# A change to a kernel

A Trainium2 kernel in raw Bass. Each change is traced through the code before it is run; then its result is given, and at the end why.

## The kernel

This version passes the check below. Parts that the changes do not touch are left out, as marked.

~~~python
import concourse.bass as bass
from concourse import mybir
from contextlib import ExitStack
fp32 = mybir.dt.float32
bf16 = mybir.dt.bfloat16
i32 = mybir.dt.int32
ALU = mybir.AluOpType
ACT = mybir.ActivationFunctionType
AX = mybir.AxisListType
P = 128
D = 64
H = 4
C = H * D
K = 8
# ... lines 15 to 18 left out
GD = 8
GB = P // GD
GT = 3
REL = 12
# ... lines 23 to 28 stand in the diff
CODE = 1024
EXACT = 256
RANGE = 60.0
# ... lines 32 to 36 left out
class Sizes:
    def __init__(self, nodes, edges):
        self.N, self.E = nodes, edges
        self.NB = -(-nodes // (P * BC)) * BC
        self.HB = self.NB + 1
        self.NG = 2 * -(-edges // (2 * P * K))
# ... lines 43 to 48 left out
        first = self.NG // 2 // NR_BUF * NR_BUF
        self.groups = (first, self.NG - first)
# ... lines 51 to 56 left out
        self.GC = self.NB * GD
# ... lines 58 to 62 left out
    def up(self):
        self.n += 1
        return self.n
def span(a, w):
    return slice(a, a + w) if isinstance(a, int) else bass.ds(a, w)
def wait(eng, semaphore, value):
    if not isinstance(value, int) or value > 0:
        eng.wait_ge(semaphore, value)
def rounds(eng, n, emit, start=0):
    if n - start > 0:
        emit(start)
    if n - start > 2:
        with eng.Fori(start + 1, n - 1) as i:
            emit(i)
    if n - start > 1:
        emit(n - 1)
# ... lines 79 to 84 left out
def paired_parts(eng, counts, emit):
    first = 0
    for h, n in enumerate(counts):
        def two(i, first=first, h=h):
# ... lines 89 to 93 left out
def before(i, j, depth, width):
    return (j - depth, i + 1) if j >= depth else (j - depth + width, i)
# ... lines 96 to 99 left out
        ins = eng.activation(dist[:, k, :], iota, ACT.Abs, bias=minus(k))
# ... lines 101 to 103 left out
def gnn_kernel(nc, x, src, dst, ea, W, att, bias, gamma, beta, W1, b1, W2, b2, out):
    z = Sizes(x.shape[0], src.shape[0])
    NB, HB = z.NB, z.HB
# ... lines 107 to 112 left out
    def sb(ctx, name, shape, dt, side=None):
        return ctx.enter_context(nc.sbuf_tensor(own(name), shape, dt, side=side))
    def ps(ctx, name, shape, dt):
        return ctx.enter_context(nc.psum_tensor(own(name), shape, dt))
    def sem(ctx, name):
        if ctx not in stages:
            stages[ctx] = []
            ctx.callback(give_back, ctx)
        stages[ctx].append(nc.alloc_semaphore(own(name)))
        return stages[ctx][-1]
# ... lines 123 to 125 left out
    with top:
        m = {"x_in": x}
        m["rows"] = [nc.dram_tensor(f"rows{h}", (P * n, RW), fp32).ap() for h, n in enumerate(z.TTR)]
        m["rows_d"] = nc.dram_tensor("rows_d", (P * z.TTD, 2), fp32).ap()
# ... lines 130 to 136 stand in the diff
        m["io128"] = sb(top, "io128", [P, P], fp32)
        m["io128b"] = sb(top, "io128b", [P, P], bf16)
        m["pidx"] = sb(top, "pidx", [P, 1], fp32)
# ... lines 140 to 142 left out
        m["onesb"] = sb(top, "onesb", [P, P], bf16)
# ... lines 144 to 157 left out
            m["ioc"] = sb(lists, "ioc", [P, z.GC], fp16)
# ... lines 159 to 161 left out
            m["codes"] = sb(lists, "codes", [P, z.NR], fp32)
# ... lines 163 to 199 left out
def key_stage(nc, z, m, sb, ps, sem, x, src, dst):
    NB, HB, NG, T = z.NB, z.HB, z.NG, z.NG * K
    with ExitStack() as ctx:
        key = sb(ctx, "key", [P, 2, T], i32)
# ... lines 204 to 231 left out
        sided = sb(ctx, "sided", [P, T], bf16)
        cum = sb(ctx, "cum", [P, 2, HB], fp32)
        blank = sb(ctx, "blanktail", [P, 5 * UT, RW], fp32)
        flatb = sb(ctx, "flatb", [P, T], bf16)
# ... lines 236 to 239 left out
        third = sb(ctx, "third", [P, 1], i32)
        gone = sb(ctx, "gone", [1, 2, HB], fp32)
# ... lines 242 to 249 stand in the diff
        made = sem(ctx, "made")
        cleared = sem(ctx, "cleared")
# ... lines 252 to 272 left out
        body = (NG - 1) * P * K
        cut = z.groups[0] * K
        def load_keys(eng, to, a, base):
            full, tail = (z.rem - base) // K, (z.rem - base) % K
            eng.dma_start(to[:, 0:T - K].rearrange("p (g k) -> p g k", k=K),
                          a[base:base + body].rearrange("(g p k) -> p g k", p=P, k=K)).then_inc(loaded, 16)
# ... lines 279 to 282 left out
            if tail:
                eng.dma_start(to[full:full + 1, T - K:T - K + tail],
                              a[base + body + full * K:z.E].rearrange("(o k) -> o k", o=1)).then_inc(loaded, 16)
# ... lines 286 to 289 left out
        def _(eng):
# ... lines 291 to 293 left out
            eng.dma_start(flat[0:rows_flat, 0:T], rows).then_inc(flat_in, 16)
            eng.dma_start(flat[rows_flat:rows_flat + 1, 0:tail_flat], tail).then_inc(flat_in, 16)
            with nc.allow_non_contiguous_dma(reason="one number of each row"):
                eng.dma_start(flat[0:rows_flat - 1, T:T + 1], rows[1:rows_flat, 0:1]).then_inc(flat_in, 16)
                eng.dma_start(flat[rows_flat - 1:rows_flat, T:T + 1], tail[:, 0:1]).then_inc(flat_in, 16)
# ... lines 299 to 314 left out
        def _(eng):
# ... lines 316 to 326 left out
            eng.dma_start(m["pairs"][0:NG * P * K, :].rearrange("(g p k) c -> p g (k c)", p=P, k=K),
                          pair[:, :, :].rearrange("p (g k) c -> p g (k c)", k=K)).then_inc(pairs_out, 16)
# ... lines 329 to 331 left out
        def _(eng):
            eng.memset(key[:, :, :], NB * P).then_inc(cleared, 1)
            eng.memset(m["xn"][:, :, :], 0.0).then_inc(cleared, 1)
            eng.memset(none[:, :, :], -1.0).then_inc(cleared, 1)
# ... lines 336 to 350 left out
            eng.memset(m["onesb"][:, :], 1.0).then_inc(made, 1)
# ... lines 352 to 369 left out
        def _(eng):
            eng.wait_ge(made, 9)
            c = Count()
            eng.tensor_scalar(m["ident"][:, :], m["io128"][:, :], m["pidx"][:, 0:1], None,
                              ALU.is_equal).then_inc(v, c.up() and 1)
            eng.tensor_scalar(m["identb"][:, :], m["io128"][:, :], m["pidx"][:, 0:1], None,
                              ALU.is_equal).then_inc(v, c.up() and 1)
            eng.tensor_scalar(m["tri"][:, :], m["io128"][:, :], m["pidx"][:, 0:1], None,
                              ALU.is_gt).then_inc(v, c.up() and 1)
            for n, q in enumerate((0, P - 1)):
                eng.tensor_scalar(pick[:, n, :], m["onesf"][:, :], m["pidx"][:, 0:1], float(q), ALU.mult,
                                  ALU.is_equal).then_inc(v, c.up() and 1)
# ... lines 382 to 388 left out
            eng.tensor_scalar(lean[:, :], m["io128"][:, 0:HB], -1.0, 0.5, ALU.mult, ALU.add).then_inc(leaning, 1)
            eng.wait_ge(flat_in, 64)
            eng.tensor_scalar(flatl[:, :], flat[:, 0:T], EXACT - 1, None, ALU.bitwise_and).then_inc(v, c.up() and 1)
            eng.tensor_scalar(eighth[:, :], flat[:, 0:T], 3, None, ALU.arith_shift_right).then_inc(v, c.up() and 1)
# ... lines 393 to 395 left out
            eng.tensor_tensor(order[:, :], flat[:, 0:T], flat[:, 1:T + 1], ALU.is_gt).then_inc(v, c.up() and 1)
            eng.wait_ge(v, c.n)
            eng.tensor_reduce(disorder[:, :], order[:, :], AX.X, ALU.add).then_inc(v, c.up() and 1)
            eng.tensor_scalar(rel[:, :], eighth[:, :], base8[:, 0:1], None, ALU.subtract).then_inc(v, c.up() and 1)
            eng.tensor_scalar(from8[:, :], m["io128"][:, 0:REL], base8[:, 0:1], 1.0, ALU.add,
                              ALU.add).then_inc(v, c.up() and 1)
            eng.wait_ge(v, c.n)
            eng.tensor_scalar(from8[:, :], from8[:, :], float(CODE), None, ALU.mult).then_inc(v, c.up() and 1)
            eng.tensor_scalar(beyond[:, :], rel[:, T - 1:T], float(REL), None, ALU.is_ge).then_inc(v, c.up() and 1)
# ... lines 405 to 409 left out
            eng.tensor_tensor(each8[:, 1:REL], upto[:, 1:REL], upto[:, 0:REL - 1], ALU.subtract).then_inc(v, c.up() and 1)
# ... lines 411 to 415 left out
                eng.tensor_scalar(steps8[j % 2][:, :], m["codes"][:, :], from8[:, j:j + 1], each8[:, j:j + 1],
                                  ALU.is_ge, ALU.mult).then_inc(step_made[j % 2], 1)
            eng.wait_ge(loaded, 16 * loads)
            eng.tensor_scalar(tmp[:, :, :], key[:, :, :], 7, None, ALU.arith_shift_right).then_inc(v, c.up() and 1)
# ... lines 420 to 423 left out
            eng.tensor_scalar(tmp[:, :, :], key[:, :, :], P - 1, None, ALU.bitwise_and).then_inc(v, c.up() and 1)
            eng.tensor_scalar(neg[:, :, :], key[:, :, :], float(NB * P), float(-P), ALU.is_ge,
                              ALU.mult).then_inc(v, c.up() and 1)
            for n in range(2):
                eng.tensor_scalar(m[("src", "dst")[n]][:, :], key[:, n, :], float(z.N - 1), None,
# ... lines 429 to 433 left out
            eng.tensor_tensor(m["lo"][:, :], tmp[:, 1, :], neg[:, 1, :], ALU.add).then_inc(v, c.up() and 1)
            eng.scalar_tensor_tensor(m["ends"][:, :, 0], tmp[:, 0, :], -1.0, neg[:, 0, :], ALU.mult,
                                     ALU.subtract).then_inc(v, c.up() and 1)
# ... lines 437 to 442 stand in the diff
            eng.wait_ge(v, c.n)
            eng.scalar_tensor_tensor(neg[:, 1, :], tmp[:, 0, :], float(CODE), tmp[:, 1, :], ALU.mult,
                                     ALU.add).then_inc(v, c.up() and 1)
            eng.wait_ge(v, c.n)
            eng.tensor_tensor(pair[:, :, 1], neg[:, 0, :], neg[:, 1, :], ALU.add).then_inc(pairs_ready, 1)
# ... lines 448 to 451 left out
            eng.tensor_tensor(wide[:, :], pse[1][:, 0:NG], wide[:, :], ALU.subtract).then_inc(v, c.up() and 1)
# ... lines 453 to 457 left out
            eng.tensor_scalar(widest[:, :], widest[:, :], float(WIN), None, ALU.is_ge).then_inc(v, c.up() and 1)
# ... lines 459 to 467 left out
            eng.tensor_tensor(many8[:, 0:z.NR - 1], startf[:, 1:z.NR], startf[:, 0:z.NR - 1],
                              ALU.subtract).then_inc(v, c.up() and 1)
# ... lines 470 to 472 left out
            eng.tensor_scalar(full8[:, :], full8[:, :], float(GT * P), None, ALU.is_gt).then_inc(v, c.up() and 1)
# ... lines 474 to 485 left out
            eng.tensor_tensor(cnt[:, :, 0:HB - 1], cum[:, :, 0:HB - 1], cum[:, :, 1:HB],
                              ALU.subtract).then_inc(v, c.up() and 1)
            eng.tensor_copy(cnt[:, :, HB - 1:HB], cum[:, :, HB - 1:HB]).then_inc(v, c.up() and 1)
            eng.wait_ge(v, c.n)
            eng.tensor_scalar(cnti[:, :, :], cnt[:, :, :], float(P * UT - 1), None, ALU.add).then_inc(v, c.up() and 1)
# ... lines 491 to 499 left out
            for h in range(2):
                eng.tensor_scalar(gone[:, h, :], uni[0:1, h, :], 0.0, None, ALU.is_equal).then_inc(v, c.up() and 1)
                eng.tensor_scalar(spare[:, h, :], m["io128"][0:1, 0:HB], float(z.NUH[h] + 1), None,
                                  ALU.add).then_inc(v, c.up() and 1)
            eng.wait_ge(v, c.n)
            eng.tensor_tensor(spare[:, :, :], spare[:, :, :], incl[0:1, 0:2, :], ALU.subtract).then_inc(v, c.up() and 1)
# ... lines 506 to 510 left out
            eng.tensor_tensor(cnt[:, :, :], incl[:, :, :], uni[:, :, :], ALU.subtract).then_inc(v, c.up() and 1)
            eng.wait_ge(v, c.n)
            eng.tensor_scalar(m["base"][:, 0:2, :], cnt[:, :, :], float(P * UT), None, ALU.mult).then_inc(v, c.up() and 1)
            for n in range(2):
                eng.tensor_tensor(cmp[:, n, :, :], uidx[:, :, None].to_broadcast([P, z.UC, HB]),
                                  incl[:, n, None, :].to_broadcast([P, z.UC, HB]), ALU.is_ge).then_inc(v, c.up() and 1)
# ... lines 517 to 520 left out
            eng.tensor_scalar(blki[:, :, :], blkf[:, :, :], float(NB), None, ALU.min).then_inc(blk_ready, 1)
# ... lines 522 to 541 left out
def tally_stage(nc, z, m, sb, ps, sem):
    HB, NG = z.HB, z.NG
    with ExitStack() as ctx:
# ... lines 545 to 571 left out
        def _(eng):
# ... lines 573 to 576 left out
            def one_hots(i):
                for j in range(2):
                    wait(eng, oh_used[j], i)
                    eng.tensor_tensor(oh[j][:, :].rearrange("p (k h) -> p k h", h=HB),
                                      m["io50"][:, None, :].to_broadcast([P, K, HB]),
                                      m["hi_dst"][:, span((2 * i + j) * K, K)][:, :, None].to_broadcast([P, K, HB]),
                                      ALU.is_equal).then_inc(oh_ready[j], 1)
# ... lines 584 to 596 left out
            eng.tensor_scalar(blki[:, :], blkf[:, :], float(z.NB), None, ALU.min).then_inc(blk_ready, 1)
        @block.tensor
        def _(eng):
            def counts(i, first=False, last=False):
                for j in range(2):
                    eng.wait_ge(oh_ready[j], i + 1)
                    eng.matmul(psc[:, 0:K * HB], m["onesb"][:, :], oh[j][:, :], start=(first and j == 0),
                               stop=(last and j == 1), skip_group_check=True).then_inc(oh_used[j], 1)
# ... lines 605 to 610 left out
def spread_stage(nc, z, m, sb, ps, sem, ea):
    NB, HB, NG = z.NB, z.HB, z.NG
    PW = PARTS * WIN
    LO = C + D
    with ExitStack() as ctx:
        rows = [sb(ctx, f"rowS{s}", [P, K, RW], fp32) for s in range(NR_BUF)]
        idx = [sb(ctx, f"idx{s}", [P, K], i32) for s in range(NR_BUF)]
        oh = [sb(ctx, f"ohr{j}", [P, K + 1, HB], bf16) for j in range(2)]
        ranks = sb(ctx, "ranks", [P, K, HB], fp32)
        eaS = [sb(ctx, f"eaS{j}", [P, K, D], fp32) for j in range(2)]
        eaT = [sb(ctx, f"eaT{j}", [P, K // 2, P], fp32) for j in range(2)]
        low = [sb(ctx, f"low{j}", [P, K * P], bf16) for j in range(2)]
# ... lines 623 to 631 stand in the diff
        psr = ps(ctx, "psr", [P, 512], fp32)
        psa = [ps(ctx, f"psa{r}", [P, 512], fp32) for r in range(2)]
        cleared, v, begun = sem(ctx, "ohpad"), sem(ctx, "v_spread"), sem(ctx, "scatter_begun")
        ea_in = [sem(ctx, f"ea_in{j}") for j in range(2)]
        ea_kept = sem(ctx, "ea_kept")
# ... lines 637 to 649 stand in the diff
        ea_g = ea[0:(NG - 1) * P * K, :].rearrange("(g p k) d -> g p k d", p=P, k=K)
        last = ea[(NG - 1) * P * K:z.E, :]
        low_g = m["dlow"].rearrange("p t -> (p t)").rearrange("(g o e) -> g o e", o=1, e=P * K)
        def step(b, s):
            return NR_BUF * b + s
        def later(b, s, d):
            return b + (s + d) // NR_BUF, (s + d) % NR_BUF
        def ea_landed(b, s):
            t = step(b, s)
            short = isinstance(t, int) and t == NG - 1 and full
            return (turns(b, s) + 1) * 16 + (16 if short else 0)
        def exists(b, s):
            return not isinstance(b, int) or step(b, s) < NG
        def dense(b):
            return not isinstance(b, int) or b < NB
        def turns(b, s):
            return NR_BUF // 2 * b + s // 2
        def closes(b, s):
            return s == 1 and (not isinstance(b, int) or 0 < b <= NB)
        def by_half(eng, emit):
# ... lines 670 to 675 stand in the diff
        @block.sync
        def _(eng):
            def load_ea(b, s):
                t = step(b, s)
# ... lines 680 to 692 left out
            def load_low(b, s):
                j = s % 2
                t = step(b, s)
                wait(eng, ohT_made, t - 1)
                a = low_g[t] if isinstance(t, int) else low_g[bass.ds(t, 1)].rearrange("a o e -> (a o) e")
                eng.dma_start(low[j][0:PW, :], a.to_broadcast([PW, P * K])).then_inc(low_in[j], 16)
            def load_window(b, s):
                j = s % 2
                t = step(b, s)
                d = eng.value_load(m["dst"][0:1, span(t * K, 1)], min_val=0, max_val=z.N - 1)
                wait(eng, pre_ready[1], t - 1)
                eng.dma_start(win[j][0:PW, :], m["ptab"][bass.ds(d * PARTS, PW), :]).then_inc(win_in[j], 16)
# ... lines 705 to 714 stand in the diff
                    load_ea(*two)
                    load_low(*two)
                more = dense(near[0])
                if more:
                    load_pairs(*near, 0)
                    load_pairs(*near, 1)
                if exists(*two):
                    load_window(*two)
                if more:
                    load_pairs(*near, 2)
                    load_pairs(*near, 3)
            def blocks(b):
                for s in range(NR_BUF):
                    body(b, s)
# ... lines 729 to 737 left out
        def _(eng):
# ... lines 739 to 751 left out
            def blocks(b, h):
                for s in range(NR_BUF):
                    scatter(b, s, h)
            by_half(eng, blocks)
            after(eng, scatter)
            for s in range(NR_BUF):
                eng.wait_ge(sent[s], (NG + NR_BUF - 1 - s) // NR_BUF * 16 * K)
        @block.vector
        def _(eng):
            steps = 2
            def hots(b, s):
# ... lines 763 to 765 left out
                eng.tensor_tensor(
                    oh[j][:, 0:K, :], m["io50"][:, None, :].to_broadcast([P, K, HB]),
                    m["hi_src"][:, span(t * K, K)][:, :, None].to_broadcast([P, K, HB]),
                    ALU.is_equal).then_inc(oh_ready, 1)
            def windows(b, s):
                j = s % 2
                t = step(b, s)
                eng.wait_ge(low_in[j], (turns(b, s) + 1) * 16)
                wait(eng, pre_ready[1], t - 1)
                eng.tensor_scalar(ohT[j][0:PW, :, :].rearrange("p l k -> p (l k)"), low[j][0:PW, :],
                                  m["wsc"][0:PW, span(t, 1)], None, ALU.is_equal).then_inc(ohT_made, 1)
            def rank(b, s, h, between):
# ... lines 778 to 787 left out
                own(eng.tensor_tensor(
                    ranks[:, :, :], psr[:, 0:K * HB].rearrange("p (k h) -> p k h", h=HB),
                    m["base"][:, h, None, :].to_broadcast([P, K, HB]), ALU.add), 0)
                if closes(b, s):
                    eng.wait_ge(deg_ready, b)
# ... lines 793 to 795 left out
                own(eng.tensor_tensor(ranks[:, :, :], ranks[:, :, :], oh[j][:, 0:K, :], ALU.mult), 1)
                assert count.n == steps
                with nc.allow_low_precision(reason="one whole number under 2**24 in each sum"):
# ... lines 799 to 819 stand in the diff
                        column(b, s, 1, k)
                rank(b, s, h, between)
                if dense(b):
                    column(b, s, 1, 2)
                    adj(b, s, 2)
                if exists(*nxt):
                    hots(*nxt)
# ... lines 827 to 843 stand in the diff
            def keep(b, s, q, u):
                t = step(b, s)
                r = q % 2
                if s == 0 and q == 0:
                    if isinstance(b, int):
# ... lines 849 to 855 stand in the diff
            def softplus(b, s, h):
                t = step(b, s)
                eng.wait_ge(pre_ready[h], t + 1)
# ... lines 859 to 865 left out
            def evacuate(b, s):
                t = step(b, s)
# ... lines 868 to 873 left out
            def body(b, s, u=None):
                nxt = later(b, s, 1)
                if u is not None:
                    keep(b, s, 0, u)
                softplus(b, s, 0)
                if u is not None:
                    keep(b, s, 1, u)
                softplus(b, s, 1)
                if exists(*nxt):
                    evacuate(*nxt)
                if u is not None:
                    keep(b, s, 2, u)
                    keep(b, s, 3, u)
                    if s == NR_BUF - 1:
                        for q in range(GQ):
                            eng.wait_ge(copied[q], step(b, s) + 1)
                        to = m["adj"][b] if isinstance(b, int) else m["adj"][bass.ds(b, 1)].rearrange("o p c -> (o p) c")
                        eng.dma_start(to, cnts[u][:, :, :, :].rearrange("p s g d -> p (s g d)")).then_inc(stored[u], 16)
# ... lines 892 to 906 left out
        def _(eng):
            def turn(b, s):
                t = step(b, s)
# ... lines 910 to 914 left out
            def count(b, s, u):
                j = s % 2
                t = step(b, s)
# ... lines 918 to 929 stand in the diff
                for d in range(1, K + 1):
                    mm = eng.matmul(psr[:, d * HB:(K + 1) * HB], m["onesb"][:, :],
                                    oh[j][:, 0:K + 1 - d, :].rearrange("p k h -> p (k h)"),
                                    start=False, stop=(d == K), skip_group_check=True)
                mm.then_inc(ranked, 1)
            def product(b, s, h):
                j = s % 2
                t = step(b, s)
                eng.wait_ge(evacuated, t + 1)
                wait(eng, exp_done[h], t)
                for a in range(2):
                    for q in range(2):
                        eng.matmul(pre[h][:, q, a * C:(a + 1) * C], eaT[j][q * D:(q + 1) * D, 2 * h + a, :],
                                   m["W2d"][q * D:(q + 1) * D, :], start=(a == 0), stop=False, skip_group_check=True)
                eng.wait_ge(ohT_made, t + 1)
                eng.wait_ge(win_in[j], (turns(b, s) + 1) * 16)
                for a in range(2):
                    for q in range(2):
                        mm = eng.matmul(pre[h][:, q, a * C:(a + 1) * C], ohT[j][0:PW, :, 4 * h + 2 * a + q],
                                        win[j][0:PW, :], start=False, stop=True, skip_group_check=True)
                mm.then_inc(pre_ready[h], 1)
            def adj(b, s, q):
                t = step(b, s)
                r = q % 2
                o, c = before(t, q, 2, GQ)
# ... lines 955 to 961 stand in the diff
                nxt = later(b, s, 1)
                if u is not None:
                    adj(b, s, 0)
                product(b, s, 0)
                if u is not None:
                    adj(b, s, 1)
                product(b, s, 1)
                if exists(*nxt):
                    turn(*nxt)
                if u is not None:
                    adj(b, s, 2)
                if exists(*nxt):
                    count(*nxt, (after_u if u is None else u if s < NR_BUF - 1 else 1 - u))
                if u is not None:
                    adj(b, s, 3)
# ... lines 977 to 989 left out
def sort_stage(nc, z, m, sb, ps, sem):
    HB, NG, T = z.HB, z.NG, z.NG * K
    n_sort = NG // 2
    with ExitStack() as ctx:
# ... lines 994 to 1006 left out
        cleared, lob_ready, deg_ready = sem(ctx, "ohpadD"), sem(ctx, "lob_ready"), sem(ctx, "deg_readyD")
# ... lines 1008 to 1038 left out
        def _(eng):
            steps = 6
            def hots(i, j):
                g = (2 * i + j) * K
                wait(eng, oh_used[j], i)
                eng.tensor_tensor(
                    oh[j][:, 0:K, :], m["io50"][:, None, :].to_broadcast([P, K, HB]),
                    m["hi_dst"][:, span(g, K)][:, :, None].to_broadcast([P, K, HB]),
                    ALU.is_equal).then_inc(oh_ready[j], 1)
                eng.tensor_tensor(
                    ohlo[j][:, :, :], m["io128b"][:, None, :].to_broadcast([P, K, P]),
                    lob[:, span(g, K)][:, :, None].to_broadcast([P, K, P]),
                    ALU.is_equal).then_inc(oh_ready[j], 1)
            def rank(i, j):
                g = (2 * i + j) * K
                step = Count()
                def own(ins):
                    ins.then_inc(v, step.up() and 1)
                    eng.wait_ge(v, (i * 2 + j) * steps + step.n)
# ... lines 1058 to 1069 left out
                eng.tensor_scalar(lane[:, :], posi[:, :], P - 1, None, ALU.bitwise_and).then_inc(v, step.up() and 1)
# ... lines 1071 to 1083 left out
            eng.wait_ge(deg_ready, 1)
            eng.tensor_copy(m["deg"][:, :], psd[:, 0:z.NB])
        @block.tensor
        def _(eng):
            def products(i):
                for j in range(2):
                    eng.wait_ge(oh_ready[j], (i + 1) * 2)
                    wait(eng, summed[j], i)
                    eng.matmul(psr[j][:, 0:(K + 1) * HB], m["tri"][:, :],
                               oh[j][:, :, :].rearrange("p k h -> p (k h)"), start=True, stop=False,
                               skip_group_check=True)
# ... lines 1095 to 1106 left out
            eng.matmul(psd[:, 0:HB], m["onesb"][:, :], oh[0][:, K, :], start=False, stop=True,
                       skip_group_check=True).then_inc(deg_ready, 1)
def chunk_transform(nc, z, ctx, sb, ps, sem, m, name, source, w_sb, w_dma, cols, finish, each=None, set_up=None):
# ... lines 1110 to 1115 left out
    copied, turned, turned_sb, times, finished, w_in, begun = (
        sem(ctx, f"{name}_{s}") for s in ("copied", "turned", "evac", "times", "finished", "w_in", "begun"))
    block = ctx.enter_context(nc.Block())
    first = 4
# ... lines 1120 to 1141 left out
    def _(eng):
        def chunk(i):
            wait(eng, turned, i)
            eng.activation(xc[:, :, :].rearrange("p b d -> p (b d)"),
                           source[:, :, :].rearrange("p b d -> p (b d)")[:, span(i * BC * D, BC * D)],
                           ACT.Copy).then_inc(copied, 1)
# ... lines 1148 to 1150 left out
            eng.activation(xT[:, first * P:BC * P], psT[1][0:D, 0:(BC - first) * P], ACT.Copy).then_inc(turned_sb, 1)
        over(eng, chunk)
    @block.tensor
    def _(eng):
        def chunk(i):
            eng.wait_ge(copied, i + 1)
# ... lines 1157 to 1177 left out
def table_stage(nc, z, m, sb, ps, sem, W):
    HB = z.HB
    with ExitStack() as ctx:
# ... lines 1181 to 1192 left out
        def finish(eng, i, psW, finished):
# ... lines 1194 to 1205 left out
            for q, w in enumerate(widths):
                eng.tensor_tensor(flat(part[:, q * per:q * per + w], w), flat(psW[q][:, 0:w], w), cols(0, q, w),
                                  ALU.subtract).then_inc(v, 1)
# ... lines 1209 to 1212 left out
            for q, w in enumerate(widths):
                eng.tensor_tensor(flat(part[:, q * per:q * per + w], w), flat(part[:, q * per:q * per + w], w),
                                  cols(1, q, w), ALU.subtract).then_inc(v, 1)
# ... lines 1216 to 1246 left out
def half_stage(nc, z, m, sb, ps, sem, att):
    HB, NU = z.HB, z.NU
    n_it = NU // BU
    with ExitStack() as ctx:
# ... lines 1251 to 1282 left out
        def _(eng):
# ... lines 1284 to 1288 left out
            def body(i, h):
                for j in range(BU):
                    wait(eng, sp_read[j], i)
                    eng.dma_start(buf[j][:, :, 0, :], tiles(i, j, h)).then_inc(row_in[j], 16)
            paired_parts(eng, z.its, body)
        @block.gpsimd
        def _(eng):
            def body(i, h):
                for j in range(BU):
                    o, c = before(i, j, PRE, BU)
                    eng.wait_ge(row_in[j], (i + 1) * 16)
                    wait(eng, o_turned[o], c)
                    eng.sem_inc(keeping, 1)
                    eng.tensor_scalar(one[j % PRE][:, 1, :], m["io128b"][:, :], buf[j][:, 1, 0, C + D:C + D + 1], 0.0,
                                      ALU.add, ALU.is_equal).then_inc(second_ready[j], 1)
                    eng.tensor_copy(m["nloA"][:, span((i * BU + j) * UT, UT)], buf[j][:, :, 0, C + D])
                    o, c = before(i, j, 2, BU)
                    wait(eng, x_turned[o], c)
                    eng.sem_inc(keeping, 1)
                    eng.tensor_copy(eaC[j % 2][:, :, :], buf[j][:, :, 0, C:C + D]).then_inc(ea_kept[j], 1)
            paired_parts(eng, z.its, body)
        @block.vector
        def _(eng):
# ... lines 1312 to 1316 left out
                eng.tensor_scalar(one[q][:, 0, :], m["io128b"][:, :], buf[j][:, 0, 0, C + D:C + D + 1], 0.0,
                                  ALU.add, ALU.is_equal).then_inc(one_ready[j], 1)
# ... lines 1319 to 1333 left out
            def body(i, h):
                for j in range(BU):
                    if not (last(i) and j + PRE >= BU):
                        places(*seg(i, j + PRE, BU))
                    finish(i, j)
                eng.wait_ge(sp_read[BU - 1], i + 1)
                w = BU * UT
                eng.tensor_copy(m["alpha"][:, :, span(i * w, w)],
                                sums[:, :].rearrange("p (t h) -> p h t", h=H)).then_inc(kept, 1)
# ... lines 1343 to 1347 left out
        def _(eng):
# ... lines 1349 to 1365 left out
            def body(i, h):
                for j in range(BU):
                    if not (last(i) and j + 2 >= BU):
                        evacuate(*seg(i, j + 2, BU))
                    if not (last(i) and j + 1 >= BU):
                        softplus(*seg(i, j + 1, BU))
# ... lines 1372 to 1377 left out
        def _(eng):
# ... lines 1379 to 1404 left out
            def body(i, h):
                for j in range(BU):
                    b = eng.value_load(m["blkS"][0:1, 0, span(i * BU + j, 1)], min_val=0, max_val=HB - 1)
                    if not (last(i) and j + 1 >= BU):
                        turn(*seg(i, j + 1, BU))
                    product(i, j, b)
# ... lines 1411 to 1413 left out
def edge_stage(nc, z, m, sb, ps, sem, att, W):
    HB, NU = z.HB, z.NU
    n_it = NU // BU
    with ExitStack() as ctx:
# ... lines 1418 to 1453 left out
        def _(eng):
# ... lines 1455 to 1470 left out
            def body(i, h):
                for j in range(BU):
                    store(i, j, h)
                    if not last(i):
                        load(i + 1, j, h)
# ... lines 1476 to 1493 left out
        def _(eng):
# ... lines 1495 to 1499 left out
                eng.tensor_scalar(one[q][:, 0, :], m["io128b"][:, :], buf[j][:, 0, 2 * D:2 * D + 1], 0.0,
                                  ALU.add, ALU.is_equal).then_inc(one_ready[j], 1)
# ... lines 1502 to 1522 left out
            def body(i, h):
                for j in range(BU):
                    if not (last(i) and j + PRE >= BU):
                        places(*seg(i, j + PRE, BU))
                    finish(i, j)
                eng.wait_ge(sp_read[BU - 1], i + 1)
                w = BU * UT
                eng.tensor_copy(m["alpha"][:, :, span(i * w, w)],
                                sums[:, :].rearrange("p (t h) -> p h t", h=H)).then_inc(kept, 1)
# ... lines 1532 to 1536 left out
        def _(eng):
# ... lines 1538 to 1562 left out
            def body(i, h):
                for j in range(BU):
                    if not (last(i) and j + PRE >= BU):
                        places(*seg(i, j + PRE, BU))
                    if not (last(i) and j + 2 >= BU):
                        evacuate(*seg(i, j + 2, BU))
                    if not (last(i) and j + 1 >= BU):
                        softplus(*seg(i, j + 1, BU))
# ... lines 1571 to 1578 left out
        def _(eng):
# ... lines 1580 to 1591 left out
            def product(i, j, b):
# ... lines 1593 to 1596 left out
                for k in range(UT):
                    xt = xeT[q][:, k * P:(k + 1) * P]
                    eng.matmul(pre[j % PRE][:, k, 1, :], xt, Wsb[:, :], start=True, stop=True)
                    eng.matmul(pre[j % PRE][:, k, 0, :], xt[D:2 * D, :], Wsb[D:2 * D, :], start=True, stop=False,
                               skip_group_check=True)
# ... lines 1602 to 1606 left out
            def body(i, h):
                for j in range(BU):
                    b = eng.value_load(m["blkS"][0:1, 0, span(i * BU + j, 1)], min_val=0, max_val=HB - 1)
                    if not (last(i) and j + 1 >= BU):
                        turn(*seg(i, j + 1, BU))
                    product(i, j, b)
# ... lines 1613 to 1774 left out
                        ins = eng.tensor_scalar(pick[:, h, :], m["io128"][:, :], loA[:, span(t, 1)],
                                                A[:, h, span(t, 1)], ALU.is_equal, ALU.mult)
# ... lines 1777 to 1786 left out
                    eng.tensor_scalar(hot[:, :], m["io128"][:, :], loA[:, span(t, 1)], None,
                                      ALU.is_equal).then_inc(hot_ready, 1)
# ... lines 1789 to 1842 left out
def message_stage(nc, z, m, sb, ps, sem):
    n_it = z.NU // BU
    with ExitStack() as ctx:
# ... lines 1846 to 1851 left out
        lanes = sb(ctx, "lanes", [P, BU * UT], fp32)
# ... lines 1853 to 1878 left out
        def _(eng):
            def second(i, h):
                wait(eng, second_ready[BU - 1], i)
                eng.sem_inc(placing, 1)
                eng.tensor_copy(lanes[:, :], m["nloA"][:, span(i * BU * UT, BU * UT)]).then_inc(lanes_kept, 1)
                wait(eng, oj_used[WEIGHED[-1]], i)
                eng.sem_inc(placing, 1)
                eng.tensor_copy(heads[:, :, :], m["alpha"][:, :, span(i * BU * UT, BU * UT)]).then_inc(heads_kept, 1)
                eng.wait_ge(lanes_kept, i + 1)
                eng.wait_ge(heads_kept, i + 1)
                for j in range(BU):
                    if j in WEIGHED:
                        eng.wait_ge(oj_in[j], (i + 1) * 16)
                    wait(eng, summed[j], i)
                    eng.sem_inc(placing, 1)
                    if j in WEIGHED:
                        eng.tensor_tensor(msg[j][:, :, 0:C].rearrange("p k (h d) -> p k h d", h=H), oj[j][:, :, :, :],
                                          heads[:, :, j * UT:(j + 1) * UT].rearrange("p h t -> p t h")[:, :, :, None]
                                          .to_broadcast([P, UT, H, D]), ALU.mult).then_inc(oj_used[j], 1)
                    else:
                        eng.tensor_scalar(one[j][:, 1, :], m["io128"][:, :], lanes[:, j * UT + 1:j * UT + 2], 0.0,
                                          ALU.add, ALU.is_equal).then_inc(second_ready[j], 1)
            paired_parts(eng, z.its, second)
        @block.scalar
        def _(eng):
# ... lines 1904 to 1910 left out
            def body(i, h):
                for j in range(BU):
                    if not (last(i) and j + 1 >= BU):
                        away(*seg(i, j + 1, BU))
                    eng.wait_ge(dist_ready, i * BU + j + 1)
                    n = UT if j in WEIGHED else 1
                    eng.activation(one[j % ND][:, 0:n, :], dist[j % ND][:, 0:n, :], ACT.Relu, bias=1.0,
                                   scale=-1.0).then_inc(one_ready[j], 1)
                    eng.copy(msg[j % ND][:, :, C:C + H],
                             m["alpha"][:, :, span((i * BU + j) * UT, UT)].rearrange("p h t -> p t h"))\
                       .then_inc(weights_ready[j], 1)
# ... lines 1922 to 1924 left out
        def _(eng):
# ... lines 1926 to 1942 left out
            def body(i, h):
                for j in range(BU):
                    b = eng.value_load(m["blkS"][0:1, 0, span(i * BU + j, 1)], min_val=0, max_val=z.HB - 1)
                    if not (last(i) and j + 2 >= BU):
                        product(*seg(i, j + 2, BU))
                    add(i, j, b)
# ... lines 1949 to 1995 left out
    NB, n_it = z.NB, z.NB // BC
# ... lines 1997 to 2161 left out
def conv_stage(nc, z, m, sb, ps, sem, b1, w, b2, out):
    NB, n_it = z.NB, z.NB // BC
    PW = (BC // 2) * P
    OPEN = 4
    with ExitStack() as ctx:
# ... lines 2167 to 2240 left out
        def _(eng):
# ... lines 2242 to 2270 left out
            def first(i):
                for j in range(BC):
                    block_sum(0, i, j)
                    if not isinstance(i, int) or i > 0:
                        if j == 1:
                            turn(i - 1)
                        if j == 3:
                            transform(i - 1)
            def second(i):
                for j in range(BC):
                    block_sum(1, i, j)
# ... lines 2282 to 2413 left out
def gather_stage(nc, z, m, sb, ps, sem, n):
    n_it = z.NUD // BU
    with ExitStack() as ctx:
# ... lines 2417 to 2429 left out
        def bodies(eng, emit):
            def pair(i):
# ... lines 2432 to 2441 left out
        def _(eng):
            eng.wait_ge(rd_in, 16)
            def emit(i, a):
                for j in range(BU):
                    wait(eng, got[a * BU + j], i * 16 * UT)
                t = (2 * i + a) * BU * UT
                eng.copy(idx[a][:, :], rd[:, span(t, BU * UT), 0].bitcast(i32)).then_inc(idx_ready[a], 1)
            bodies(eng, emit)
        @block.gpsimd
        def _(eng):
            eng.memset(m["agg"][:, :, :], 0.0).then_inc(cleared, 1)
            eng.wait_ge(wrote, 16)
            def emit(i, a):
                eng.wait_ge(idx_ready[a], i + 1)
                for j in range(BU):
                    s = a * BU + j
                    wait(eng, summed[s], i)
                    eng.sem_inc(begun, 1)
                    for k in range(UT):
                        eng.indirect_dma_start(
                            out=g[s][:, k, :], out_offset=None, in_=m["gtab"][n],
                            in_offset=bass.IndirectOffsetOnAxis(ap=idx[a][:, j * UT + k:j * UT + k + 1], axis=0))\
                           .then_inc(got[s], 16)
            bodies(eng, emit)
        @block.vector
        def _(eng):
# ... lines 2468 to 2475 left out
                    eng.tensor_scalar(one[q][:, k, :], m["io128"][:, :],
                                      rd[:, span(t, 1), 1],
                                      None, ALU.is_equal).then_inc(one_ready[s], 1)
# ... lines 2479 to 2487 left out
            def emit(i, a):
                for j in range(BU):
                    places(i, a, j)
                    add(i, a, j)
            bodies(eng, emit)
        @block.tensor
        def _(eng):
            def emit(i, a):
                for j in range(BU):
                    s, q = a * BU + j, j % 2
                    o, c = before(i, s, BU, NS)
                    eng.wait_ge(one_ready[s], (i + 1) * UT)
                    eng.wait_ge(got[s], (i + 1) * 16 * UT)
                    wait(eng, added[o], c)
                    for k in range(UT):
                        mm = eng.matmul(psg[j][:, 0:D], one[q][:, k, :], g[s][:, k, :], start=(k == 0),
                                        stop=(k == UT - 1))
                    mm.then_inc(summed[s], 1)
            bodies(eng, emit)
def close_stage(nc, z, m, sb, ps, sem, n, b, out):
    NB = z.NB
# ... lines 2509 to 2563 left out
~~~

## The check

Each version is built for the chip and then run in the instruction-level simulator with its race detector on. The run must end, and the outputs must be finite and agree with the reference within bounds. A version can fail by a data race, a semaphore race, a deadlock, NaN or inf, wrong values, a read of memory that it has not written, or a refusal by the build. The simulator fills memory that was never written with NaN and refuses most reads of bytes that still belong to an earlier tile. The race detector takes semaphore waits and drains, with what follows from them, as order. Queue order serves between TensorE's matmuls and transposes, except in the row-tile case below; on another engine it does not order a compute instruction's write after an earlier compute instruction's read, whatever the distance. It also counts as data races, when nothing orders them, two engines on one PSUM bank and 32-partition quadrant, reads included; two matmuls from different row tiles of one tiling mode into one bank and quadrant; and two Pool instructions in which different Q7 cores both read or both write the same 16 partitions, the cores being counted from each operand's start partition. A wait on an engine's compute instruction covers its earlier compute instructions. Most reads of SBUF or PSUM bytes last written under another tensor's name are refused, padding included.

## Change 1, to the kernel above

~~~diff
--- before.py
+++ after.py
@@ -23,6 +23,7 @@
 WIN = 42
 PARTS = 3
 EARLY = 2
+FIELDS = 3
 RW = C + D + 2
 NR_BUF = 4
 GQ = GB // NR_BUF
@@ -130,7 +131,7 @@
         m["ptab"] = nc.dram_tensor("ptab", (HB * P * PARTS, C), bf16).ap()
         m["dlow"] = nc.dram_tensor("dlow", (P, z.NG * K), bf16).ap()
         m["blk"] = nc.dram_tensor("blk", (3, P * z.UC), i32).ap()
-        m["pairs"] = nc.dram_tensor("pairs", (z.NG * P * K + GT * P, 2), fp32).ap()
+        m["pairs"] = nc.dram_tensor("pairs", (z.NG * P * K + GT * P, FIELDS), fp32).ap()
         m["adj"] = nc.dram_tensor("adj", (NB, P, NB * P), bf16).ap()
         m["gtab"] = [nc.dram_tensor(f"gtab{n}", (NB * P, D), fp32).ap() for n in range(2)]
         m["io50"] = sb(top, "io50", [P, HB], bf16)
@@ -242,8 +243,8 @@
         spare = sb(ctx, "spare", [1, 2, HB], fp32)
         thirdf = sb(ctx, "thirdf", [P, 1], fp32)
         widest = sb(ctx, "widest", [P, 1], fp32)
-        pair = sb(ctx, "pair", [P, T, 2], fp32)
-        none = sb(ctx, "none", [P, GT, 2], fp32)
+        pair = sb(ctx, "pair", [P, T, FIELDS], fp32)
+        none = sb(ctx, "none", [P, GT, FIELDS], fp32)
         psq = [ps(ctx, f"psq{n}", [P, 512], fp32) for n in range(2)]
         psc = ps(ctx, "psc", [P, 512], fp32)
         pse = [ps(ctx, f"pse{n}", [P, 512], fp32) for n in range(2)]
@@ -437,6 +438,7 @@
             eng.tensor_copy(m["ends"][:, :, 1].bitcast(i32), m["dst"][:, :]).then_inc(v, c.up() and 1)
             eng.wait_ge(v, c.n)
             eng.tensor_copy(pair[:, :, 0], m["ends"][:, :, 0]).then_inc(v, c.up() and 1)
+            eng.tensor_scalar(pair[:, :, 2], key[:, 1, :], float(CODE // GD), None, ALU.mult).then_inc(v, c.up() and 1)
             eng.tensor_scalar(tmp[:, 0, :], key[:, 1, :], 3, None, ALU.arith_shift_right).then_inc(v, c.up() and 1)
             eng.tensor_scalar(tmp[:, 1, :], key[:, 1, :], GD - 1, None, ALU.bitwise_and).then_inc(v, c.up() and 1)
             eng.tensor_scalar(neg[:, 0, :], m["hi_src"][:, :], float(GD), None, ALU.mult).then_inc(v, c.up() and 1)
@@ -623,9 +625,11 @@
         ohT = [sb(ctx, f"ohT{j}", [P, P, K], bf16) for j in range(2)]
         win = [sb(ctx, f"win{j}", [P, C], bf16) for j in range(2)]
         lg = [sb(ctx, f"lgS{h}", [P, 2, 2 * C], fp32) for h in range(2)]
-        pair = [sb(ctx, f"pairS{q}", [P, GT, 2], fp32) for q in range(GQ)]
-        one_s = [sb(ctx, f"one_s{r}", [P, GT, P], bf16) for r in range(2)]
-        one_c = [sb(ctx, f"one_c{r}", [P, GT, z.GC], bf16) for r in range(2)]
+        pair = [sb(ctx, f"pairS{j}", [P, GQ, GT, FIELDS], fp32) for j in range(2)]
+        lanes = sb(ctx, "lanesS", [P, GQ, GD], fp32)
+        hotd = [sb(ctx, f"hotd{u}", [P, GT, NR_BUF, GQ, GD], bf16) for u in range(2)]
+        one_s = [sb(ctx, f"one_s{q}", [P, GT, P], bf16) for q in range(GQ)]
+        one_c = [sb(ctx, f"one_c{q}", [P, GT, z.GC], bf16) for q in range(GQ)]
         cnts = [sb(ctx, f"cnts{u}", [P, NB, GB, GD], bf16) for u in range(2)]
         turned = ps(ctx, "turnedS", [P, K // 2, P], fp32)
         pre = [ps(ctx, f"preS{h}", [P, 2, 2 * C], fp32) for h in range(2)]
@@ -637,13 +641,15 @@
         sent = [sem(ctx, f"sent{s}") for s in range(NR_BUF)]
         low_in = [sem(ctx, f"low_in{j}") for j in range(2)]
         win_in = [sem(ctx, f"win_in{j}") for j in range(2)]
-        pair_in, cols_made, built, copied = ([sem(ctx, f"{n}{q}") for q in range(GQ)] for n in (
-            "pair_in", "cols_made", "built", "copied"))
+        pair_in = [[sem(ctx, f"pair_in{j}{q}") for q in range(GQ)] for j in range(2)]
+        cols_made, built, copied = ([sem(ctx, f"{n}{q}") for q in range(GQ)] for n in (
+            "cols_made", "built", "copied"))
         oh_ready, ohT_made, ranked, summed, idx_ready, turned_ready, evacuated = (sem(ctx, n) for n in (
             "oh_ready", "ohT_made", "ranked", "summed", "idx_ready", "turned_ready", "evacuated"))
         pre_ready, exp_done, out_ready = ([sem(ctx, f"{n}S{h}") for h in range(2)] for n in (
             "pre_ready", "exp_done", "out_ready"))
         deg_ready = sem(ctx, "deg_ready")
+        lanes_made, hotd_made = sem(ctx, "lanes_made"), sem(ctx, "hotd_made")
         stored = [sem(ctx, f"adj_stored{u}") for u in range(2)]
         block = ctx.enter_context(nc.Block())
         full, tail = z.rem // K, z.rem % K
@@ -670,6 +676,18 @@
             cut = z.groups[0] // NR_BUF
             rounds(eng, cut, lambda b: emit(b, 0))
             rounds(eng, NB, lambda b: emit(b, 1), cut)
+        def by_half_in_twos(eng, emit):
+            cut = z.groups[0] // NR_BUF
+            assert cut % 2 == 1 and NB % 2 == 1
+            def first(i):
+                emit(2 * i, 0, 0)
+                emit(2 * i + 1, 0, 1)
+            def second(i):
+                emit(cut + 2 * i, 1, 1)
+                emit(cut + 2 * i + 1, 1, 0)
+            rounds(eng, cut // 2, first)
+            emit(cut - 1, 0, 0)
+            rounds(eng, (NB - cut) // 2, second)
         def after(eng, emit):
             for t in range(NR_BUF * NB, NG):
                 emit(t // NR_BUF, t % NR_BUF)
@@ -705,10 +723,11 @@
             def load_pairs(b, s, q):
                 t = step(b, s)
                 e = eng.value_load(m["startS"][0:1, span(t * GQ + q, 1)], min_val=0, max_val=NG * P * K)
-                wait(eng, cols_made[q], t)
-                eng.dma_start(pair[q][:, :, :].rearrange("p k c -> p (k c)"),
+                wait(eng, cols_made[q], t - 1)
+                wait(eng, hotd_made, t - 1)
+                eng.dma_start(pair[s % 2][:, q, :, :].rearrange("p k c -> p (k c)"),
                               m["pairs"][bass.ds(e, GT * P), :].rearrange("(p k) c -> p (k c)", k=GT))\
-                   .then_inc(pair_in[q], 16)
+                   .then_inc(pair_in[s % 2][q], 16)
             def body(b, s):
                 near, two = later(b, s, 1), later(b, s, 2)
                 if exists(*two):
@@ -799,21 +818,31 @@
                     eng.tensor_reduce(idx[s][:, :], ranks[:, :, :], AX.X, ALU.add).then_inc(idx_ready, 1)
             def column(b, s, q, k):
                 t = step(b, s)
-                r = q % 2
                 if k == 0:
-                    eng.wait_ge(pair_in[q], (t + 1) * 16)
-                    o, c = before(t, q, 2, GQ)
-                    wait(eng, built[o], c)
-                eng.tensor_scalar(one_c[r][:, k, :], m["ioc"][:, :], m["codes"][:, span(t * GQ + q, 1)],
-                                  pair[q][:, k, 1:2], ALU.add, ALU.is_equal)
-                ins = eng.tensor_scalar(one_s[r][:, k, :], m["io128b"][:, :], pair[q][:, k, 0:1], 0.0, ALU.add,
+                    eng.wait_ge(pair_in[s % 2][q], (turns(b, s) + 1) * 16)
+                    wait(eng, built[q], t)
+                eng.tensor_scalar(one_c[q][:, k, :], m["ioc"][:, :], m["codes"][:, span(t * GQ + q, 1)],
+                                  pair[s % 2][:, q, k, 1:2], ALU.add, ALU.is_equal)
+                ins = eng.tensor_scalar(one_s[q][:, k, :], m["io128b"][:, :], pair[s % 2][:, q, k, 0:1], 0.0, ALU.add,
                                         ALU.is_equal)
                 if k == GT - 1:
                     ins.then_inc(cols_made[q], 1)
             def adj(b, s, q):
                 for k in range(GT):
                     column(b, s, q, k)
-            def body(b, s, h=1):
+            def lane_hots(b, s, u):
+                t = step(b, s)
+                if s == 0:
+                    wait(eng, deg_ready, b - 1)
+                for q in range(GQ):
+                    eng.wait_ge(cols_made[q], t + 1)
+                for k in range(GT):
+                    ins = eng.scalar_tensor_tensor(hotd[u][:, k, s, :, :],
+                                                   pair[s % 2][:, :, k, 2:3].to_broadcast([P, GQ, GD]),
+                                                   m["codes"][:, span(t * GQ, 1)], lanes[:, :, :], ALU.subtract,
+                                                   ALU.is_equal)
+                ins.then_inc(hotd_made, 1)
+            def body(b, s, h=1, u=0):
                 nxt = later(b, s, 1)
                 def between(k):
                     if dense(b):
@@ -827,17 +856,22 @@
                     windows(*nxt)
                 if dense(b):
                     adj(b, s, 3)
+                    lane_hots(b, s, u)
                 if dense(nxt[0]):
                     adj(*nxt, 0)
-            def blocks(b, h):
+            def blocks(b, h, u):
                 for s in range(NR_BUF):
-                    body(b, s, h)
+                    body(b, s, h, u)
+            for q in range(GQ):
+                eng.tensor_scalar(lanes[:, q, :], m["io128"][:, 0:GD], float(CODE // GD), float(q * CODE),
+                                  ALU.mult, ALU.add).then_inc(lanes_made, 1)
+            eng.wait_ge(lanes_made, GQ)
             for j in range(2):
                 eng.memset(oh[j][:, K, :], 0.0).then_inc(cleared, 1)
             hots(0, 0)
             windows(0, 0)
             adj(0, 0, 0)
-            by_half(eng, blocks)
+            by_half_in_twos(eng, blocks)
             after(eng, body)
         @block.scalar
         def _(eng):
@@ -849,7 +883,6 @@
                         wait(eng, stored[u], b // 2 * 16)
                     else:
                         eng.wait_ge(stored[u], (b - u) * 8)
-                    wait(eng, deg_ready, b - 1)
                 eng.wait_ge(built[q], t + 1)
                 eng.activation(cnts[u][:, :, GQ * s + q, :], psa[r][:, 0:z.GC].rearrange("p (t d) -> p t d", d=GD),
                                ACT.Copy).then_inc(copied[q], 1)
@@ -918,12 +951,11 @@
                 eng.wait_ge(oh_ready, t + 1)
                 wait(eng, summed, t)
                 if closes(b, s):
-                    for q in range(GQ):
-                        eng.wait_ge(copied[q], t - 1)
-                    for c in range(NB):
+                    eng.wait_ge(hotd_made, t - 1)
+                    for k in range(GT):
                         mm = eng.matmul(psr[:, (K + 1) * HB:(K + 1) * HB + 1],
-                                        cnts[1 - u][:, c, :, :].rearrange("p g d -> p (g d)"), m["onesb"][:, 0:1],
-                                        start=(c == 0), stop=(c == NB - 1), skip_group_check=True)
+                                        hotd[1 - u][:, k, :, :, :].rearrange("p s q d -> p (s q d)"),
+                                        m["onesb"][:, 0:1], start=(k == 0), stop=(k == GT - 1), skip_group_check=True)
                     mm.then_inc(deg_ready, 1)
                 eng.matmul(psr[:, 0:(K + 1) * HB], m["tri"][:, :], oh[j][:, :, :].rearrange("p k h -> p (k h)"),
                            start=True, stop=False, skip_group_check=True)
@@ -955,7 +987,7 @@
                 eng.wait_ge(cols_made[q], t + 1)
                 wait(eng, copied[o], c)
                 for k in range(GT):
-                    mm = eng.matmul(psa[r][:, 0:z.GC], one_s[r][:, k, :], one_c[r][:, k, :], start=(k == 0),
+                    mm = eng.matmul(psa[r][:, 0:z.GC], one_s[q][:, k, :], one_c[q][:, k, :], start=(k == 0),
                                     stop=(k == GT - 1))
                 mm.then_inc(built[q], 1)
             def body(b, s, u=None, after_u=1):
~~~

### Trace

1. The hunks in order.
 - `FIELDS = 3` is added. DRAM `pairs`, key-stage `pair` and `none` go from two to three columns.
 - A `tensor_scalar` writes `pair[:, :, 2]` from `key[:, 1, :]`.
 - Spread buffers: `pair` becomes two tiles over `GQ`; `lanes` and `hotd[2]` are new; `one_s` and `one_c` go from 2 to 4.
 - Semaphores: `pair_in[j][q]`, `lanes_made`, `hotd_made`.
 - `by_half_in_twos` supplies a parity `u` to the vector loop.
 - `load_pairs` takes new waits and a new destination.
 - `column` is indexed by `q`, and `lane_hots` is added.
 - ScalarE loses `wait(eng, deg_ready, b - 1)`.
 - The degree matmul reads `hotd` instead of `cnts`, and its `copied` waits go.
 - `adj` on TensorE indexes by `q`.

2. Key stage. `pair[:, :, 2]` is dst times CODE // GD = 128. It is issued before `pair[:, :, 1]`, which increments `pairs_ready`. A wait on that instruction covers earlier VectorE instructions, and a `wait_ge(v, c.n)` follows as well. The DMA rearranges the whole `pair` tile, so each row becomes 24 floats on both sides. `none` is filled whole with -1.0. The store of `none` is in left-out lines. The int32 input is converted to fp32; dst is at most NB*128, and with NB near 49 the product is about 800,000, below 2^24, so it is exact.

3. Do the numbers match? Field 1 is (dst >> 3)*1024 + 8*hi_src + (dst & 7), compared with `ioc + codes`, which implies codes[r] = 1024*r for group r (the line filling it is left out). Field 2 is dst*128 = 1024*r + 128*(dst & 7). With r = 4t + q, `subtract` of `codes[:, 4t]` gives 1024*q + 128*lane. `lanes[:, q, d]` = 128*d + 1024*q, which is equal exactly for the right group and lane. Edges of another group inside a window match no lane of that q. The filler -1 becomes negative and the pad key is beyond every dense group, so neither matches.

4. Degree matmul shape. `hotd[1 - u][:, k, :, :, :]` flattens to 4*4*8 = 128 stationary columns; the moving operand is `onesb[:, 0:1]`, bf16 as well. Output row 32s + 8q + d is node (16b + 4s + q)*8 + d within block b, the same order as `g d` before. Three matmuls, start at k = 0, sum 3*128 edge rows per group. By the PSUM page of the Trainium skill a start clears the bank's written bits but not the data, so the later `tri` start leaves the degree column in place, and the later outputs stop at (K + 1)*HB.

5. Is `hotd` complete when read? `closes(b, 1)` has t = 4b + 1 and waits `hotd_made >= 4b`. `lane_hots` adds one per step, so steps 0 to 4b - 1 are done, the whole of block b - 1. At b = 1 it waits 4; at b = NB = 49, 196 = 49*4. Every k and s slice is written before then. Closed by `eng.wait_ge(hotd_made, t - 1)`.

6. Is `hotd[u]` overwritten early? Block b writes over block b - 2, which count(b - 1, 1) reads, taking `deg_ready` to b - 1. `if s == 0: wait(eng, deg_ready, b - 1)` waits for exactly that. b = 0 and 1 skip at non-positive values; b = 2 waits 1; b = 48 waits 47. Closed by that line.

7. Parity. The VectorE loop gives blocks 0, 1, ..., cut - 1 as 0, 1, ..., 0 for odd cut, then cut gets 1. So u = b mod 2. TensorE `count` gets parity of the next block: `1 - u` after s = 3, and `after_u=1` for block 49, thus reading hotd[0], where block 48 wrote. The assert needs cut odd and NB odd. NB = 49 fits `io50` and `(K+1)*HB+1` within 512. NG must exceed 197 for block 49's close; NG of 200 to 206 gives NG//2//4 = 25, odd, and 198 would give 24. The sizes are not printed, so whether the assert fires is not decidable here; nothing printed shows it failing. With cut 25 the trips are 12 pairs, block 24 alone, 12 pairs from 25 to 48. The last pair is integer, so `dense(49)` closes correctly.

8. Pair buffer reuse. The load for step t goes into `pair[t % 2]`, last read at step t - 2. Readers are `column`, counted by cols_made[q] = t - 1, and `lane_hots`, hotd_made = t - 1. Both are waited. Step 2 waits 1 and 1. The semaphore `pair_in[s % 2][q]` gets one DMA in flight at a time, since the previous one was consumed before the cols_made increment; the reader waits (2b + s//2 + 1)*16, matching per-parity counts. No intermediate value is shared by two transfers, the hazard named by the DMA page of the Trainium skill.

9. One-hots. `one_s[q]` and `one_c[q]` at step t wait `built[q] >= t`, the matmul of step t - 1. `psa[r]` keeps its `copied[o]` wait. `lane_hots` waits `cols_made[q] >= t + 1` for all q after `adj(b, s, 3)`, so it holds no future condition; each q's `pair_in` was already waited on this engine.

10. Deadlock? Sync body t - 1 loads pairs for t, needing hotd_made t - 1 from VectorE body t - 2. VectorE needs those pairs only in the last line of body t - 1. Load_window(t + 1), queued between pair loads, feeds product(t + 1), later still. TensorE count(b, 1) waits lane_hots(b - 1, 3), which needs `built` only up to the preceding step. The cycle does not close.

11. Removed waits. ScalarE's `deg_ready` wait protected `cnts` from TensorE reads that no longer exist; the `stored[u]` wait against DMA stays. TensorE's `copied` waits guarded reading `cnts`; the `psr` bank keeps `wait(eng, summed, t)`.

12. Legality and space. The `scalar_tensor_tensor` has two SBUF inputs starting at partition 0, a [P,1] fp32 scalar and shapes [P, 4, 8]. `lanes` is waited by `lanes_made >= 4`. Spread growth is about 8 KiB per partition, and the key stage gains 4T, about 6.4 KiB; totals cannot be formed, but the printed spread buffers come to roughly 110 KiB.

13. Weighing: no ordering or value fault emerged. The riskiest access is VectorE overwriting `hotd[u]` against the TensorE degree read, closed by `wait(eng, deg_ready, b - 1)`. The remaining doubt is the unseen sizes for space and the assert. The forecast is a pass.

Verdict before the run: it passes the check (chance of passing: 82 in 100).

### Result

The version passed the check. It also gave the right result on a Trainium2 chip.

## Why change 1 passed

A near version failed with a semaphore race:

~~~text
SemaphoreRace: SP (I-2504) increments semaphore 114:pair_in0 from 16 to 32 and is not ordered after DVE (I-4696)'s wait for it >= 16, which can be met by SP (I-2443) (incremented it to 16) and also by this update: on hardware the wait may pass after either.
~~~

From that version to this one:

~~~diff
--- before.py
+++ after.py
@@ -642,6 +642,7 @@
         low_in = [sem(ctx, f"low_in{j}") for j in range(2)]
         win_in = [sem(ctx, f"win_in{j}") for j in range(2)]
-        pair_in, cols_made, built, copied = ([sem(ctx, f"{n}{q}") for q in range(GQ)] for n in (
-            "pair_in", "cols_made", "built", "copied"))
+        pair_in = [[sem(ctx, f"pair_in{j}{q}") for q in range(GQ)] for j in range(2)]
+        cols_made, built, copied = ([sem(ctx, f"{n}{q}") for q in range(GQ)] for n in (
+            "cols_made", "built", "copied"))
         oh_ready, ohT_made, ranked, summed, idx_ready, turned_ready, evacuated = (sem(ctx, n) for n in (
             "oh_ready", "ohT_made", "ranked", "summed", "idx_ready", "turned_ready", "evacuated"))
@@ -727,5 +728,5 @@
                 eng.dma_start(pair[s % 2][:, q, :, :].rearrange("p k c -> p (k c)"),
                               m["pairs"][bass.ds(e, GT * P), :].rearrange("(p k) c -> p (k c)", k=GT))\
-                   .then_inc(pair_in[q], 16)
+                   .then_inc(pair_in[s % 2][q], 16)
             def body(b, s):
                 near, two = later(b, s, 1), later(b, s, 2)
@@ -819,5 +820,5 @@
                 t = step(b, s)
                 if k == 0:
-                    eng.wait_ge(pair_in[q], (t + 1) * 16)
+                    eng.wait_ge(pair_in[s % 2][q], (turns(b, s) + 1) * 16)
                     wait(eng, built[q], t)
                 eng.tensor_scalar(one_c[q][:, k, :], m["ioc"][:, :], m["codes"][:, span(t * GQ + q, 1)],
~~~

The tightest place is the pair load. The change doubles the buffer to `pair[s % 2]` and relaxes the load's wait to `wait(eng, cols_made[q], t - 1)`, so the load for step t may be issued while the load for step t - 1 has not yet landed, let alone been consumed.

With one semaphore per q, as in the near version, that makes two increments in flight on `pair_in0`. The message shows it: an SP update from 16 to 32 is not ordered after the VectorE wait for >= 16, which the earlier update was meant to meet. The message names no steps; likely these are the loads for steps 0 and 1, since the step 1 load waits `cols_made[0]` and `hotd_made` only for 0, which `wait` skips.

`pair_in[s % 2][q]` separates them. The load for step t waits until `cols_made[q]` reaches t - 1, which the columns of step t - 2 supply. Those columns follow their own wait on the same semaphore, so the previous increment of that parity is already consumed. The reader counts per parity: `(turns(b, s) + 1) * 16` gives 16 for steps 0 and 1, 32 for steps 2 and 3.

The rule comes from the message and from the DMA page of the Trainium skill: one semaphore for each in-flight slot, not one for each stream.

The trace in hindsight. The forecast was right. Step 8 decided it: it tied the load's `cols_made` wait to the per-parity semaphore and named the hazard that the near run shows.

Step 10 is false in "VectorE needs those pairs only in the last line of body t - 1": that line reads them for q = 0 alone; the columns of q = 1 to 3, and `lane_hots` for every q, read them in body t. The cycle still does not close.

Step 7 guessed NB = 49 and NG of 200 to 206; step 3 rested on the left-out filling of `codes`. The result settles the assert and the space doubt of step 12.

To carry over. When a change double-buffers a DMA destination and lets the next load issue before the previous one is consumed, with nothing ordering it after the previous one's completion either, check that each slot has its own completion semaphore and that the reader's count is per slot.
